# Transformer block: head-mixing linear attention, MLP, and pooled top-two expert mixture

A Trainium2 kernel in raw Bass, and a series of changes to it. Each change is traced through the code, then its result is given.

The kernel cuts 8192 tokens into 16 tiles of 512 and software-pipelines the stages `L`, `D1`, `D2`, `B`, `A1`, `A2`, `C`, `E` and `F` over them, with `G` computing the expert gate once per batch. The sync queue moves data through DRAM scratch, the tensor engine fills the PSUM banks `pt`, `pq` and `ps`, the scalar and vector engines empty them, and Pool does powers and residual adds. Every engine replays the same `walk`, and each `wait` call takes a semaphore count computed by `at` from the per-stage increments in `INC`, starting from the `"P"` entries. Tiles of `x_sb`, `x2_sb` and `zT` live in rings of four slots, while `feat`, `hid` and `ot` are reused under several names. The closing wait on `out_stored` covers all 16 stores.

## The inputs

The reference program's inputs, by name, type and shape:

~~~text
L0_attn_q_x: float32 [4, 2048, 256]
L0_attn_ln1_w: float32 [256]
L0_attn_ln1_b: float32 [256]
L0_attn_wq: float32 [256, 256]
L0_attn_bq: float32 [256]
L0_attn_wk: float32 [256, 256]
L0_attn_bk: float32 [256]
L0_attn_wv: float32 [256, 256]
L0_attn_bv: float32 [256]
L0_attn_wo: float32 [256, 256]
L0_attn_bo: float32 [256]
L0_attn_ln2_w: float32 [256]
L0_attn_ln2_b: float32 [256]
L0_attn_fc_w: float32 [256, 1024]
L0_attn_fc_b: float32 [1024]
L0_attn_proj_w: float32 [1024, 256]
L0_attn_proj_b: float32 [256]
L0_ffn_gate_w: float32 [8, 256]
L0_ffn_gate_b: float32 [8]
L0_ffn_expert_w: float32 [8, 256, 256]
L0_ffn_expert_b: float32 [8, 256]
~~~

## The kernel

This version passes the check below.

~~~python
import numpy as np
from contextlib import ExitStack
import concourse.bass as bass
from concourse import mybir
BATCH, SEQ, D = 4, 2048, 256
H, HD = 16, 16
MLP = 4 * D
E = 8
P = 128
NC = D // P
NM = MLP // P
T = 512
SUB = T // P
TILES = BATCH * SEQ // T
PER_BATCH = SEQ // T
RING = 4
NQ = 4
QT = T // NQ
TB = 4
GG = QT // TB
RG = 8
ROUNDS = GG // RG
EPS = 1e-5
DEN_EPS = 1e-6
LAG = {"L": 0, "D1": 0, "D2": 0, "B": 1, "A1": 2, "A2": 2, "C": 2, "E": 2, "F": 6}
FULL = ["L", "A1", "F", "A2", "B", "D1", "C", "D2", "E"]
INC = {
    "pt_full0": {"P": 1, "D2": 1, "B": 2, "C": 1, "E": 1, "F": 1, "G": 1},
    "pt_free0": {"P": 1, "D2": 1, "B": 2, "C": 1, "E": 1, "F": 1, "G": 1},
    "pt_full1": {"D2": 1, "B": 2, "C": 1, "E": 1, "F": 1},
    "pt_free1": {"D2": 1, "B": 2, "C": 1, "E": 1, "F": 1},
    "pq_full0": {"D2": 3, "B": 2, "A2": 1, "C": 5, "F": E},
    "pq_free0": {"D2": 3, "B": 2, "A2": 1, "C": 5, "F": E},
    "pq_full1": {"D2": 3, "B": 2, "A2": 1, "C": 5, "F": E},
    "pq_free1": {"D2": 3, "B": 2, "A2": 1, "C": 5, "F": E},
    "ps_full0": {"B": 4}, "ps_free0": {"B": 4},
    "ps_full1": {"B": 4}, "ps_free1": {"B": 4},
    "x_in": {"L": 16},
    "var_ready": {"D1": 1, "A2": 1, "C": 1},
    "rstd_ready": {"D1": 1, "A2": 1, "C": 1},
    "xhat_ready": {"D1": 1},
    "exp_ready": {"D2": 4},
    "feat_ready": {"D2": 4},
    "q_out": {"D2": 16}, "k_out": {"D2": 16}, "v_out": {"D2": 16},
    "q_in": {"D2": 64}, "k_in": {"D2": 64}, "v_in": {"D2": 128},
    "nd_out": {"B": 128}, "nd_in": {"B": 32},
    "attnT_ready": {"A1": 1},
    "y_ready": {"A2": 1}, "yb_ready": {"A2": 1}, "s_ready": {"A2": 1},
    "h_ready": {"A2": 1},
    "z_ready": {"C": 1},
    "pool_ready": {"G": 1}, "logit_ready": {"G": 1}, "gexp_ready": {"G": 1},
    "acc_ready": {"F": 2 * E},
    "out_stored": {"F": 16},
    "dve_chain": {"D1": 2, "A1": 2, "A2": 2, "C": 2, "G": 7},
    "pool_chain": {"A2": 1},
}
class Place:
    def __init__(self, stage, i, base, rates):
        self.stage, self.i, self.base, self.rates = stage, i, base, rates
        self.t = i - LAG[stage] if stage in LAG else None
    def at(self, name, more=0):
        value = self.base.get(name, 0) + more
        for index, rate in self.rates:
            if rate.get(name, 0):
                value = index * rate[name] + value
        return value
def total(stages):
    out = {}
    for name, by in INC.items():
        out[name] = sum(by.get(s, 0) for s in stages)
    return out
def plus(a, b, times=1):
    return {k: a.get(k, 0) + times * b.get(k, 0) for k in INC}
def walk(eng, run):
    base = total(["P"])
    def stages(names, i, rates):
        nonlocal base
        for s in names:
            run(Place(s, i, base, rates))
            base = plus(base, total([s]))
    def loop(lo, hi, names):
        nonlocal base
        rate = total(names)
        at = base
        with eng.Fori(0, hi - lo) as k:
            stages(names, k + lo, [(k, rate)])
        base = plus(at, rate, hi - lo)
    def drop(*out):
        return [s for s in FULL if s not in out]
    stages(["L", "D1", "D2"], 0, [])
    stages(["L", "B", "D1", "D2"], 1, [])
    loop(2, 6, drop("F"))
    at, rate, epoch = base, total(FULL), plus(total(["G"]), total(FULL), PER_BATCH)
    with eng.Fori(0, 2) as e:
        stages(["G"], 0, [(e, epoch)])
        with eng.Fori(0, PER_BATCH) as k:
            stages(FULL, e * PER_BATCH + k + 6, [(e, epoch), (k, rate)])
    base = plus(at, epoch, 2)
    stages(["G"], 0, [])
    loop(14, 16, FULL)
    stages(drop("L", "D1", "D2"), 16, [])
    stages(drop("L", "B", "D1", "D2"), 17, [])
    stages(["G"], 0, [])
    loop(18, 22, ["F"])
def build(nc, x, wqkv, wo, fcw, pjw, gw, ew, cols, rows, ident_d, mask_d, out):
    f32 = mybir.dt.float32
    ALU = mybir.AluOpType
    ACT = mybir.ActivationFunctionType
    AX = mybir.AxisListType.X
    ctx = ExitStack()
    with ctx:
        def sb(name, shape):
            return ctx.enter_context(nc.sbuf_tensor(name, shape, f32))
        def sem(name):
            return ctx.enter_context(nc.semaphore(name))
        w_qkv = sb("w_qkv", [P, 3, NC, D])
        w_o = sb("w_o", [P, NC, D])
        w_fc = sb("w_fc", [P, NC, MLP])
        w_pj = sb("w_pj", [P, NM, D])
        w_g = sb("w_g", [P, NC, E])
        w_e = sb("w_e", [P, E, NC, D])
        NCOL = 2 * 4 + 3 * NC + NM + E * NC
        col = sb("col", [P, NCOL])
        ln1w, ln1b, ln2w, ln2b = (col[:, NC * n:NC * (n + 1)] for n in range(4))
        b_qkv = col[:, 8:8 + 3 * NC]
        b_fc = col[:, 8 + 3 * NC:8 + 3 * NC + NM]
        b_e = col[:, 8 + 3 * NC + NM:NCOL]
        row = sb("row", [P, 2 * D + E])
        ident = sb("ident", [P, P])
        mask = sb("mask", [P, TB * H])
        mhalf = sb("mhalf", [P, 2 * SUB])
        x_sb = sb("x_sb", [P, RING, SUB, D])
        x2_sb = sb("x2_sb", [P, RING, SUB, D])
        zT = sb("zT", [P, RING, NC, T])
        pooled = sb("pooled", [P, NC, RING])
        mv1 = sb("mv1", [P, RING, SUB, 2])
        rs1 = sb("rs1", [P, RING, 2, SUB])
        stat = sb("stat", [P, SUB, 6])
        mv = sb("mv", [P, SUB, 2])
        var2 = sb("var2", [P, 2, SUB])
        rs = sb("rs", [P, SUB])
        xhat = sb("xhat", [P, SUB, D])
        hn = sb("hn", [P, SUB, D])
        z = sb("z", [P, SUB, D])
        xhT = sb("xhT", [P, NC, T])
        hT = sb("hT", [P, NC, T])
        expb = sb("expb", [P, 2, T])
        relub = sb("relub", [P, 2, T])
        feat = sb("feat", [P, 3, NC, T])
        out_sb = feat[:, 0].rearrange("p c t -> p (c t)").rearrange("p (s d) -> p s d", d=D)
        acc = feat[:, 1]
        ge = feat[:, 2]
        hid = sb("hid", [P, NM, T])
        qd = hid[:, 0:4].rearrange("p a b -> p (a b)").rearrange("p (h t) -> p h t", t=QT)
        kd = hid[:, 4:8].rearrange("p a b -> p (a b)").rearrange("p (h t) -> p h t", t=QT)
        vd = sb("vd", [P, 2, H, QT // 2])
        vb = sb("vb", [P, 2 * GG, 64])
        am = sb("am", [P, 2, 2, RG * 64])
        ot = sb("ot", [P, H, QT])
        nd = ot[:, :, :].rearrange("p h t -> p (h t)").rearrange("p (n c t) -> p n c t", n=2, c=NC)
        attnT = sb("attnT", [P, NC, T])
        x1 = sb("x1", [P, SUB, D])
        s_sb = sb("s_sb", [P, SUB, D])
        pb128 = sb("pb128", [P, NC, P])
        held_at = sb("held_at", [P, 1])
        g8 = sb("g8", [P, 6, E])
        gs = sb("gs", [P, 4])
        pt = [ctx.enter_context(nc.psum_tensor(f"pt{n}", [P, 512], f32)) for n in range(2)]
        pq = [ctx.enter_context(nc.psum_tensor(f"pq{n}", [P, 512], f32)) for n in range(2)]
        ps = [[ctx.enter_context(nc.psum_tensor(f"ps{n}{p}", [P, 512], f32)) for p in range(2)] for n in range(2)]
        qkv_dram = [nc.dram_tensor(f"scratch_{n}", (D, T), f32, kind="Internal").ap() for n in "qkv"]
        nd_dram = nc.dram_tensor("scratch_nd", (2, D, T), f32, kind="Internal").ap()
        S = {name: sem(name) for name in INC}
        w_in = [sem(f"w_in{n}") for n in range(10)]
        fold_done = sem("fold_done")
        const_done = sem("const_done")
        x_t = x.rearrange("(n s p) d -> n p s d", s=SUB, p=P)
        out_t = out.rearrange("(n s p) d -> n p s d", s=SUB, p=P)
        block = ctx.enter_context(nc.Block())
        held = sem("held")
        def waiter(eng, own=False):
            def wait(name, value):
                if not isinstance(value, int) or value > 0:
                    eng.wait_ge(S[name], value)
                    if own and not isinstance(value, int):
                        eng.sem_inc(held, 1)
            return wait
        @block.sync
        def _(sp):
            wait = waiter(sp, own=True)
            for n, (dst, src) in enumerate([
                (ident[:, :], ident_d), (col[:, :], cols), (w_qkv[:, :, :, :], wqkv), (row[:, :], rows),
                (mask[:, :], mask_d), (w_fc[:, :, :], fcw), (w_o[:, :, :], wo), (w_pj[:, :, :], pjw),
                (w_g[:, :, :], gw), (w_e[:, :, :, :], ew),
            ]):
                sp.dma_start(dst, src).then_inc(w_in[n], 16)
            def run(p):
                at = p.at
                if p.stage == "L":
                    wait("xhat_ready", at("xhat_ready"))
                    sp.dma_start(x_sb[:, p.t % RING], x_t[p.t]).then_inc(S["x_in"], 16)
                if p.stage == "D2":
                    for n, c in enumerate("qkv"):
                        wait(f"{c}_in", at(f"{c}_in"))
                        if n < 2:
                            wait("feat_ready", at("feat_ready", 2 * n + 2))
                        else:
                            for b in range(2):
                                wait(f"pq_free{b}", at(f"pq_free{b}", 3))
                        sp.dma_start(qkv_dram[n].rearrange("(c p) t -> p c t", p=P),
                                     feat[:, n]).then_inc(S[f"{c}_out"], 16)
                    wait("pq_full1", at("pq_full1"))
                    for n, (c, dst) in enumerate((("q", qd), ("k", kd))):
                        wait(f"{c}_out", at(f"{c}_out", 16))
                        src = qkv_dram[n].rearrange("(h d) t -> d h t", d=HD)
                        for q in range(NQ):
                            sp.dma_start(dst[32 * q:32 * q + HD], src[:, :, QT * q:QT * (q + 1)]).then_inc(S[f"{c}_in"], 16)
                    wait("v_out", at("v_out", 16))
                    if isinstance(p.t, int) and p.t == 0:
                        sp.wait_ge(const_done, 5)
                    for j in range(NQ):
                        src = qkv_dram[2].rearrange("(h d) (p b j t) -> p j b d h t", d=HD, p=2, b=2, j=2)
                        for b in range(2):
                            sp.dma_start(vd[32 * j:32 * j + HD, b], src[j // 2, j % 2, b]).then_inc(S["v_in"], 16)
                if p.stage == "B":
                    for b in range(2):
                        wait(f"pq_free{b}", at(f"pq_free{b}", ROUNDS // 2))
                    for q in range(NQ):
                        for n in range(2):
                            sp.dma_start(nd_dram[n].rearrange("(h e) t -> e h t", e=HD)[:, :, QT * q:QT * (q + 1)],
                                         ot[32 * q + HD * n:32 * q + HD * (n + 1)]).then_inc(S["nd_out"], 16)
                    wait("nd_out", at("nd_out", 128))
                    for n in range(2):
                        sp.dma_start(nd[:, n], nd_dram[n].rearrange("(c p) t -> p c t", p=P)).then_inc(S["nd_in"], 16)
                if p.stage == "F":
                    for u in range(2):
                        wait(f"pt_free{u}", at(f"pt_free{u}", 1))
                    sp.dma_start(out_t[p.t], out_sb).then_inc(S["out_stored"], 16)
            walk(sp, run)
            sp.wait_ge(S["out_stored"], 16 * TILES)
        @block.gpsimd
        def _(pool):
            wait = waiter(pool)
            nc.gpsimd.memset(mhalf[:, :], -0.5).then_inc(const_done, 1)
            nc.gpsimd.memset(vd[:, :, :, :], 0.0).then_inc(const_done, 1)
            nc.gpsimd.memset(vb[:, :, :], 0.0).then_inc(const_done, 1)
            pool.wait_ge(const_done, 3)
            nc.gpsimd.memset(vb[0:64, :, HD:2 * HD], 1.0).then_inc(const_done, 1)
            nc.gpsimd.memset(vb[64:128, :, 32 + HD:32 + 2 * HD], 1.0).then_inc(const_done, 1)
            pool.wait_ge(const_done, 5)
            pool.wait_ge(w_in[3], 16)
            def rows_of(lo):
                return row[:, lo:lo + D].unsqueeze(1).broadcast_to([P, SUB, D])
            def run(p):
                at = p.at
                if p.stage == "D1":
                    wait("var_ready", at("var_ready", 1))
                    nc.gpsimd.tensor_tensor(rs1[:, p.t % RING], var2[:, :, :],
                                            mhalf[:, :].rearrange("p (a s) -> p a s", a=2), ALU.pow).then_inc(S["rstd_ready"], 1)
                if p.stage == "A2":
                    wait("xhat_ready", at("xhat_ready"))
                    nc.gpsimd.tensor_tensor(s_sb[:, :, :], x_sb[:, p.t % RING], rows_of(D), ALU.add).then_inc(S["pool_chain"], 1)
                    wait("y_ready", at("y_ready", 1))
                    nc.gpsimd.tensor_tensor(x1[:, :, :], x1[:, :, :], rows_of(0), ALU.add).then_inc(S["yb_ready"], 1)
                    wait("var_ready", at("var_ready", 1))
                    nc.gpsimd.tensor_tensor(rs[:, :], var2[:, 0], mhalf[:, 0:SUB], ALU.pow).then_inc(S["rstd_ready"], 1)
                    for u in range(2):
                        wait(f"pq_free{u}", at(f"pq_free{u}", 1))
                    wait("pool_chain", at("pool_chain", 1))
                    nc.gpsimd.tensor_tensor(s_sb[:, :, :], s_sb[:, :, :], x1[:, :, :], ALU.add).then_inc(S["s_ready"], 1)
                if p.stage == "C":
                    wait("var_ready", at("var_ready", 1))
                    nc.gpsimd.tensor_tensor(rs[:, :], var2[:, 0], mhalf[:, 0:SUB], ALU.pow).then_inc(S["rstd_ready"], 1)
            walk(pool, run)
        @block.scalar
        def _(act):
            wait = waiter(act)
            act.wait_ge(fold_done, 1)
            def run(p):
                at = p.at
                if p.stage == "D2":
                    for c in range(NC):
                        wait(f"pt_full{c}", at(f"pt_full{c}", 1))
                        nc.scalar.activation(xhT[:, c], pt[c][:, :], ACT.Identity).then_inc(S[f"pt_free{c}"], 1)
                    wait("acc_ready", at("acc_ready"))
                    for j in range(3 * NC):
                        wait(f"pq_full{j % 2}", at(f"pq_full{j % 2}", j // 2 + 1))
                        if j < 2 * NC:
                            wait("feat_ready", at("feat_ready", max(j - 1, 0)))
                            nc.scalar.activation(expb[:, j % 2], pq[j % 2][:, :], ACT.Exp,
                                                 bias=b_qkv[:, j:j + 1]).then_inc(S["exp_ready"], 1)
                        else:
                            if j == 2 * NC:
                                wait("v_out", at("v_out"))
                            dst = feat[:, 2, j % 2].rearrange("p (q j t g) -> p j q t g", q=NQ, j=2, t=TB)
                            src = pq[j % 2][:, :].rearrange("p (q t j g) -> p j q t g", q=NQ, j=2, t=TB)
                            for half in range(2):
                                last = nc.scalar.activation(dst[:, half], src[:, half], ACT.Identity,
                                                            bias=b_qkv[:, j:j + 1])
                            last.then_inc(S[f"pq_free{j % 2}"], 1)
                if p.stage == "B":
                    if isinstance(p.t, int) and p.t == 0:
                        act.wait_ge(const_done, 5)
                    for u in range(4):
                        wait(f"pt_full{u % 2}", at(f"pt_full{u % 2}", u // 2 + 1))
                        src = pt[u % 2][:, :].rearrange("p (g j e) -> p j g e", g=4, j=NQ)
                        dst = vb[:, :, :].rearrange("p (j g) e -> p j g e", j=NQ)[:, :, 4 * u:4 * u + 4]
                        for b in range(2):
                            last = nc.scalar.activation(dst[64 * b:64 * b + 64, :, :, 32 * b:32 * b + HD],
                                                        src[64 * b:64 * b + 64, :, :, 0:HD], ACT.Identity)
                        last.then_inc(S[f"pt_free{u % 2}"], 1)
                    wait("attnT_ready", at("attnT_ready"))
                    for r in range(ROUNDS):
                        wait(f"pq_full{r % 2}", at(f"pq_full{r % 2}", r // 2 + 1))
                        dst = ot[:, :, :].rearrange("p h (t g) -> p g h t", t=TB)[:, RG * r:RG * (r + 1)]
                        src = pq[r % 2][:, :].rearrange("p (g h t) -> p g h t", g=RG, h=H)
                        nc.scalar.activation(dst, src, ACT.Identity).then_inc(S[f"pq_free{r % 2}"], 1)
                if p.stage == "C":
                    for c in range(NC):
                        wait(f"pt_full{c}", at(f"pt_full{c}", 1))
                        nc.scalar.activation(hT[:, c], pt[c][:, :], ACT.Identity).then_inc(S[f"pt_free{c}"], 1)
                    for m in range(NM):
                        wait(f"pq_full{m % 2}", at(f"pq_full{m % 2}", m // 2 + 1))
                        nc.scalar.activation(hid[:, m], pq[m % 2][:, :], ACT.Gelu,
                                             bias=b_fc[:, m:m + 1]).then_inc(S[f"pq_free{m % 2}"], 1)
                if p.stage == "E":
                    for c in range(NC):
                        wait(f"pt_full{c}", at(f"pt_full{c}", 1))
                        nc.scalar.activation(zT[:, p.t % RING, c], pt[c][:, :], ACT.Identity,
                                             accum_out=pooled[:, c, bass.ds(p.t % RING, 1)]).then_inc(S[f"pt_free{c}"], 1)
                if p.stage == "G":
                    wait("logit_ready", at("logit_ready", 1))
                    nc.scalar.activation(g8[:, 3], g8[:, 2], ACT.Exp).then_inc(S["gexp_ready"], 1)
                if p.stage == "F":
                    wait("v_out", at("v_out"))
                    for j in range(2 * E):
                        wait(f"pq_full{j % 2}", at(f"pq_full{j % 2}", j // 2 + 1))
                        wait("acc_ready", at("acc_ready", max(j - 1, 0)))
                        nc.scalar.activation(ge[:, j % 2], pq[j % 2][:, :], ACT.Gelu,
                                             bias=b_e[:, j:j + 1]).then_inc(S[f"pq_free{j % 2}"], 1)
            walk(act, run)
        @block.vector
        def _(dve):
            wait = waiter(dve)
            dve.wait_ge(w_in[1], 16)
            dve.wait_ge(S["pt_full0"], 1)
            nc.vector.tensor_tensor(col[:, 8:8 + 3 * NC + NM], col[:, 8:8 + 3 * NC + NM],
                                    pt[0][:, 0:3 * NC + NM], ALU.add).then_inc(S["pt_free0"], 1)
            for n in range(3):
                for c in range(NC):
                    nc.vector.tensor_scalar(w_qkv[:, n, c], w_qkv[:, n, c], ln1w[:, c:c + 1], None, ALU.mult)
            for c in range(NC):
                last = nc.vector.tensor_scalar(w_fc[:, c], w_fc[:, c], ln2w[:, c:c + 1], None, ALU.mult)
            last.then_inc(fold_done, 1)
            dve.wait_ge(w_in[3], 16)
            dve.wait_ge(w_in[4], 16)
            dve.wait_ge(const_done, 5)
            def run(p):
                at = p.at
                links = [0]
                def link(ins):
                    links[0] += 1
                    ins.then_inc(S["dve_chain"], 1)
                    wait("dve_chain", at("dve_chain", links[0]))
                def transposed():
                    wait("pt_free0", at("pt_free0"))
                    wait("pt_free1", at("pt_free1"))
                def hold():
                    nc.vector.memset(held_at[:, :], 0.0)
                def stats(src, into):
                    hold()
                    for s in range(SUB):
                        last = nc.vector.bn_stats(stat[:, s], src[:, s])
                    link(last)
                    hold()
                    for s in range(SUB):
                        last = nc.vector.bn_aggr(into[:, s], stat[:, s])
                    link(last)
                def normed(dst, src, mean, rstd):
                    for s in range(SUB):
                        last = nc.vector.tensor_scalar(dst[:, s], src[:, s], mean(s), rstd(s), ALU.subtract, ALU.mult)
                    return last
                if p.stage in ("D1", "A2"):
                    slot = p.t % RING
                    m1 = mv1[:, slot]
                    r1 = rs1[:, slot]
                if p.stage == "D1":
                    wait("x_in", at("x_in"))
                    stats(x_sb[:, slot], mv)
                    nc.vector.tensor_copy(m1, mv[:, :, :])
                    nc.vector.tensor_scalar(var2[:, 0], mv[:, :, 1], 1.0 + EPS, EPS * EPS, ALU.mult, ALU.add)
                    nc.vector.tensor_scalar(var2[:, 1], mv[:, :, 1], EPS, None, ALU.add).then_inc(S["var_ready"], 1)
                    wait("rstd_ready", at("rstd_ready", 1))
                    transposed()
                    normed(xhat, x_sb[:, slot], lambda s: m1[:, s, 0:1], lambda s: r1[:, 0, s:s + 1]).then_inc(S["xhat_ready"], 1)
                if p.stage == "D2":
                    wait("out_stored", at("out_stored"))
                    for j in range(2 * NC):
                        if j % NC == 0:
                            c = "qk"[j // NC]
                            wait(f"{c}_out", at(f"{c}_out"))
                        wait("exp_ready", at("exp_ready", j + 1))
                        nc.vector.tensor_scalar(relub[:, j % 2], pq[j % 2][:, :], b_qkv[:, j:j + 1], 0.0,
                                                ALU.add, ALU.max).then_inc(S[f"pq_free{j % 2}"], 1)
                        wait(f"pq_free{j % 2}", at(f"pq_free{j % 2}", j // 2 + 1))
                        nc.vector.scalar_tensor_tensor(feat[:, j // NC, j % NC], expb[:, j % 2], 1.0, relub[:, j % 2],
                                                       ALU.min, ALU.add).then_inc(S["feat_ready"], 1)
                if p.stage == "B":
                    for r in range(ROUNDS):
                        if r >= 2:
                            wait(f"pq_full{r % 2}", at(f"pq_full{r % 2}", (r - 2) // 2 + 1))
                        for h in range(2):
                            wait(f"ps_full{r % 2}", at(f"ps_full{r % 2}", 2 * (r // 2) + h + 1))
                            nc.vector.tensor_tensor(am[:, r % 2, h].rearrange("p (g n) -> p g n", g=RG),
                                                    ps[r % 2][h][:, :].rearrange("p (g n) -> p g n", g=RG),
                                                    mask[:, :].unsqueeze(1).broadcast_to([P, RG, TB * H]),
                                                    ALU.mult).then_inc(S[f"ps_free{r % 2}"], 1)
                if p.stage == "A1":
                    wait("nd_in", at("nd_in"))
                    link(nc.vector.tensor_scalar(nd[:, 1], nd[:, 1], DEN_EPS, None, ALU.add))
                    link(nc.vector.reciprocal(nd[:, 1], nd[:, 1]))
                    nc.vector.tensor_tensor(attnT[:, :, :], nd[:, 0], nd[:, 1], ALU.mult).then_inc(S["attnT_ready"], 1)
                if p.stage == "A2":
                    wait("s_ready", at("s_ready"))
                    normed(x1, x_sb[:, slot], lambda s: m1[:, s, 0:1], lambda s: r1[:, 1, s:s + 1]).then_inc(S["y_ready"], 1)
                    wait("yb_ready", at("yb_ready", 1))
                    for u in range(2):
                        wait(f"pq_full{u}", at(f"pq_full{u}", 1))
                        o = x1[:, 2 * u:2 * u + 2].rearrange("p s d -> p (s d)")
                        nc.vector.tensor_tensor(o, o, pq[u][:, :], ALU.add).then_inc(S[f"pq_free{u}"], 1)
                    wait("pq_free1", at("pq_free1", 1))
                    stats(x1, mv)
                    nc.vector.tensor_scalar(var2[:, 0], mv[:, :, 1], EPS, None, ALU.add).then_inc(S["var_ready"], 1)
                    wait("rstd_ready", at("rstd_ready", 1))
                    transposed()
                    normed(hn, x1, lambda s: mv[:, s, 0:1], lambda s: rs[:, s:s + 1]).then_inc(S["h_ready"], 1)
                if p.stage == "C":
                    wait("s_ready", at("s_ready"))
                    x2 = x2_sb[:, p.t % RING]
                    for u in range(2):
                        wait(f"pq_full{u}", at(f"pq_full{u}", 5))
                        nc.vector.tensor_tensor(x2[:, 2 * u:2 * u + 2], pq[u][:, :].rearrange("p (s d) -> p s d", d=D),
                                                s_sb[:, 2 * u:2 * u + 2], ALU.add).then_inc(S[f"pq_free{u}"], 1)
                    wait("pq_free1", at("pq_free1", 5))
                    stats(x2, mv)
                    nc.vector.tensor_scalar(var2[:, 0], mv[:, :, 1], EPS, None, ALU.add).then_inc(S["var_ready"], 1)
                    wait("rstd_ready", at("rstd_ready", 1))
                    transposed()
                    normed(z, x2, lambda s: mv[:, s, 0:1], lambda s: rs[:, s:s + 1]).then_inc(S["z_ready"], 1)
                if p.stage == "G":
                    transposed()
                    link(nc.vector.reduce_sum(gs[:, 0:NC], pooled[:, :, :], AX))
                    for c in range(NC):
                        last = nc.vector.tensor_copy(pb128[:, c], gs[:, c:c + 1].broadcast_to([P, P]))
                    last.then_inc(S["pool_ready"], 1)
                    wait("pt_full0", at("pt_full0", 1))
                    link(nc.vector.scalar_tensor_tensor(g8[:, 0], pt[0][:, 0:E], 1.0 / SEQ, row[:, 2 * D:2 * D + E],
                                                        ALU.mult, ALU.add))
                    hold()
                    link(nc.vector.max(g8[:, 1], g8[:, 0]))
                    nc.vector.tensor_scalar(g8[:, 2], g8[:, 0], g8[:, 1, 0:1], None, ALU.subtract).then_inc(S["logit_ready"], 1)
                    link(nc.vector.tensor_scalar(g8[:, 4], g8[:, 0], g8[:, 1, 1:2], None, ALU.is_ge))
                    wait("gexp_ready", at("gexp_ready", 1))
                    link(nc.vector.tensor_tensor(g8[:, 3], g8[:, 3], g8[:, 4], ALU.mult))
                    link(nc.vector.reduce_sum(gs[:, 2:3], g8[:, 3], AX))
                    link(nc.vector.reciprocal(gs[:, 3:4], gs[:, 2:3]))
                    nc.vector.tensor_scalar(g8[:, 5], g8[:, 3], gs[:, 3:4], None, ALU.mult).then_inc(S["pt_free0"], 1)
                if p.stage == "F":
                    wait("pt_free0", at("pt_free0"))
                    wait("k_out", at("k_out"))
                    for j in range(2 * E):
                        e, m = j // 2, j % 2
                        wait(f"pq_free{m}", at(f"pq_free{m}", e + 1))
                        if e == 0:
                            ins = nc.vector.tensor_scalar(acc[:, m], ge[:, m], g8[:, 5, 0:1], None, ALU.mult)
                        else:
                            wait("acc_ready", at("acc_ready", j - 1))
                            ins = nc.vector.scalar_tensor_tensor(acc[:, m], ge[:, m], g8[:, 5, e:e + 1], acc[:, m],
                                                                 ALU.mult, ALU.add)
                        ins.then_inc(S["acc_ready"], 1)
                    wait("q_out", at("q_out"))
                    wait("out_stored", at("out_stored"))
                    for u in range(2):
                        wait(f"pt_full{u}", at(f"pt_full{u}", 1))
                        nc.vector.tensor_tensor(out_sb[:, 2 * u:2 * u + 2], pt[u][:, :].rearrange("p (s d) -> p s d", d=D),
                                                x2_sb[:, p.t % RING, 2 * u:2 * u + 2], ALU.add).then_inc(S[f"pt_free{u}"], 1)
            walk(dve, run)
        @block.tensor
        def _(pe):
            wait = waiter(pe)
            for n in (0, 1, 2, 5):
                pe.wait_ge(w_in[n], 16)
            for n in range(3 * NC + NM):
                for c in range(NC):
                    if n < 3 * NC:
                        w, b = w_qkv[:, n // NC, c, P * (n % NC):P * (n % NC + 1)], ln1b[:, c:c + 1]
                    else:
                        w, b = w_fc[:, c, P * (n - 3 * NC):P * (n - 3 * NC + 1)], ln2b[:, c:c + 1]
                    last = nc.tensor.matmul(pt[0][:, n:n + 1], w, b, start=(c == 0), stop=(c == NC - 1))
            last.then_inc(S["pt_full0"], 1)
            pe.wait_ge(fold_done, 1)
            for n in range(6, 10):
                pe.wait_ge(w_in[n], 16)
            def run(p):
                at = p.at
                def bank_q(n, k):
                    wait(f"pq_free{n}", at(f"pq_free{n}", k))
                def transposes(src):
                    for c in range(NC):
                        wait(f"pt_free{c}", at(f"pt_free{c}"))
                        for s in range(SUB):
                            last = nc.tensor.transpose(pt[c][:, P * s:P * (s + 1)], src[:, s, P * c:P * (c + 1)], ident[:, :])
                        last.then_inc(S[f"pt_full{c}"], 1)
                def copied(k):
                    for c in range(2):
                        wait(f"pt_free{c}", at(f"pt_free{c}", k))
                if p.stage == "D2":
                    wait("xhat_ready", at("xhat_ready"))
                    transposes(xhat)
                    copied(1)
                    for j in range(3 * NC):
                        bank_q(j % 2, j // 2)
                        for c in range(NC):
                            last = nc.tensor.matmul(pq[j % 2][:, :], w_qkv[:, j // NC, c, P * (j % NC):P * (j % NC + 1)],
                                                    xhT[:, c], start=(c == 0), stop=(c == NC - 1))
                        last.then_inc(S[f"pq_full{j % 2}"], 1)
                if p.stage == "B":
                    wait("v_in", at("v_in"))
                    for u in range(4):
                        wait(f"pt_free{u % 2}", at(f"pt_free{u % 2}", u // 2))
                        for g in range(4):
                            last = nc.tensor.transpose(pt[u % 2][:, P * g:P * (g + 1)],
                                                       vd[:, :, :, :].rearrange("p b h t -> p (b h t)")[:, 4 * u + g::GG // 2], ident[:, :])
                        last.then_inc(S[f"pt_full{u % 2}"], 1)
                    wait("q_in", at("q_in"))
                    wait("k_in", at("k_in"))
                    def weighted(r):
                        wait(f"ps_free{r % 2}", at(f"ps_free{r % 2}", 2 * (r // 2) + 2))
                        bank_q(r % 2, r // 2)
                        for g in range(RG):
                            for h in range(2):
                                last = nc.tensor.matmul(pq[r % 2][64 * h:64 * h + 64, 64 * g:64 * g + 64],
                                                        vb[:, GG * h + RG * r + g], am[:, r % 2, h, 64 * g:64 * g + 64],
                                                        start=True, stop=True)
                        last.then_inc(S[f"pq_full{r % 2}"], 1)
                    def block_of(src, q, gg):
                        return src[q:q + HD].rearrange("d h t -> d (h t)")[:, gg::GG]
                    for r in range(ROUNDS):
                        wait(f"ps_free{r % 2}", at(f"ps_free{r % 2}", 2 * (r // 2)))
                        for h in range(2):
                            for g in range(RG):
                                gg = RG * r + g
                                for b in range(2):
                                    q = 32 * (2 * h + b)
                                    last = nc.tensor.matmul(ps[r % 2][h][64 * b:64 * b + 64, 64 * g:64 * g + 64],
                                                            block_of(kd, q, gg), block_of(qd, q, gg),
                                                            start=True, stop=True)
                            last.then_inc(S[f"ps_full{r % 2}"], 1)
                        if r == 1:
                            copied(2)
                        if r >= 1:
                            weighted(r - 1)
                    weighted(ROUNDS - 1)
                if p.stage == "A2":
                    wait("attnT_ready", at("attnT_ready"))
                    for u in range(2):
                        bank_q(u, 0)
                        for s in range(2):
                            for c in range(NC):
                                lo = P * (2 * u + s)
                                last = nc.tensor.matmul(pq[u][:, D * s:D * (s + 1)], attnT[:, c, lo:lo + P], w_o[:, c],
                                                        start=(c == 0), stop=(c == NC - 1))
                        last.then_inc(S[f"pq_full{u}"], 1)
                if p.stage == "C":
                    wait("h_ready", at("h_ready"))
                    transposes(hn)
                    copied(1)
                    for m in range(NM):
                        bank_q(m % 2, m // 2)
                        for c in range(NC):
                            last = nc.tensor.matmul(pq[m % 2][:, :], w_fc[:, c, P * m:P * (m + 1)], hT[:, c],
                                                    start=(c == 0), stop=(c == NC - 1))
                        last.then_inc(S[f"pq_full{m % 2}"], 1)
                    bank_q(0, NM // 2)
                    bank_q(1, NM // 2)
                    for u in range(2):
                        bank_q(u, 4)
                        for s in range(2):
                            for m in range(NM):
                                lo = P * (2 * u + s)
                                last = nc.tensor.matmul(pq[u][:, D * s:D * (s + 1)], hid[:, m, lo:lo + P], w_pj[:, m],
                                                        start=(m == 0), stop=(m == NM - 1))
                        last.then_inc(S[f"pq_full{u}"], 1)
                if p.stage == "E":
                    wait("z_ready", at("z_ready"))
                    transposes(z)
                if p.stage == "G":
                    wait("pool_ready", at("pool_ready", 1))
                    wait("pt_free0", at("pt_free0"))
                    for c in range(NC):
                        last = nc.tensor.matmul(pt[0][:, 0:E], pb128[:, c], w_g[:, c], start=(c == 0), stop=(c == NC - 1))
                    last.then_inc(S["pt_full0"], 1)
                if p.stage == "F":
                    copied(0)
                    for j in range(2 * E):
                        e, m = j // 2, j % 2
                        bank_q(m, e)
                        for c in range(NC):
                            last = nc.tensor.matmul(pq[m][:, :], w_e[:, e, c, P * m:P * (m + 1)], zT[:, p.t % RING, c],
                                                    start=(c == 0), stop=(c == NC - 1))
                        last.then_inc(S[f"pq_full{m}"], 1)
                    wait("acc_ready", at("acc_ready", 2 * E))
                    for u in range(2):
                        wait(f"pt_free{u}", at(f"pt_free{u}"))
                        for s in range(2):
                            for m in range(NC):
                                lo = P * (2 * u + s)
                                last = nc.tensor.transpose(pt[u][:, D * s + P * m:D * s + P * (m + 1)],
                                                           acc[:, m, lo:lo + P], ident[:, :])
                        last.then_inc(S[f"pt_full{u}"], 1)
            walk(pe, run)
def kernel(**inputs):
    import concourse.bacc as bacc
    from concourse.bass_utils import run_bass_kernel_spmd
    get = {k.replace("L0_", ""): np.asarray(v) for k, v in inputs.items()}
    def chunks(w):
        return np.moveaxis(w.reshape(-1, P, *w.shape[1:]), 1, 0)
    arrays = {
        "x": get["attn_q_x"].reshape(BATCH * SEQ, D),
        "wqkv": np.stack([chunks(get["attn_w" + n]) for n in "qkv"], 1),
        "wo": chunks(get["attn_wo"]),
        "fcw": chunks(get["attn_fc_w"]),
        "pjw": chunks(get["attn_proj_w"]),
        "gw": chunks(get["ffn_gate_w"].T),
        "ew": np.stack([chunks(w.T) for w in get["ffn_expert_w"]], 1),
        "cols": np.concatenate([chunks(get[n]) for n in (
            "attn_ln1_w", "attn_ln1_b", "attn_ln2_w", "attn_ln2_b", "attn_bq", "attn_bk", "attn_bv", "attn_fc_b")]
            + [chunks(b) for b in get["ffn_expert_b"]], 1),
        "rows": np.tile(np.concatenate([get["attn_bo"], get["attn_proj_b"], get["ffn_gate_b"]])[None], (P, 1)),
        "ident": np.eye(P, dtype=np.float32),
        "mask": (np.arange(P)[:, None] % TB == np.arange(TB * H)[None] % TB).astype(np.float32),
    }
    nc = bacc.Bacc("TRN2", target_bir_lowering=False, num_devices=1)
    maps, args = {}, []
    for name, a in arrays.items():
        a = np.ascontiguousarray(a)
        maps[f"in_{name}"] = a
        args.append(nc.dram_tensor(f"in_{name}", a.shape, mybir.dt.from_np(a.dtype), kind="ExternalInput").ap())
    out = nc.dram_tensor("out", (BATCH * SEQ, D), mybir.dt.float32, kind="ExternalOutput").ap()
    build(nc, *args, out)
    r = run_bass_kernel_spmd(nc, [maps], core_ids=[0])
    return r.results[0]["out"].reshape(BATCH, SEQ, D)
~~~

## The check

Each version is built for the chip and then run in the instruction-level simulator with its race detector on. The run must end, and the outputs must be finite and agree with the reference within bounds. A version can fail by a data race (a PSUM bank conflict among them), a semaphore race, a deadlock, NaN or inf, wrong values, a read of memory that it has not written, or a refusal by the build. The simulator fills memory that was never written with NaN and refuses most reads of bytes that still belong to an earlier tile.

## Change 1, to the kernel above

~~~diff
--- before.py
+++ after.py
@@ -249,6 +249,9 @@
             nc.gpsimd.memset(vb[64:128, :, 32 + HD:32 + 2 * HD], 1.0).then_inc(const_done, 1)
             pool.wait_ge(const_done, 5)
             pool.wait_ge(w_in[3], 16)
+            pool.sem_inc(S["s_ready"], 1)
+            pool.sem_inc(S["acc_ready"], 1)
+            pool.sem_inc(S["out_stored"], 16)
             def rows_of(lo):
                 return row[:, lo:lo + D].unsqueeze(1).broadcast_to([P, SUB, D])
             def run(p):
~~~

The change makes the Pool queue raise `s_ready` by 1, `acc_ready` by 1 and `out_stored` by 16 before its `walk`, with `INC` as it was. Two things are to be checked: whether the `s_ready` wait in `C` holds the vector engine's read of `s_sb` until Pool's last add for that tile, and whether the `acc_ready` waits in `F` keep each `ge` half until it is read.

`at("s_ready")` in `C` already counts that tile's `A2`, so the first `C` waits for 1, which Pool's early increment supplies. At indices 2 to 15 `D1` lies between: the vector engine's `wait("rstd_ready", at("rstd_ready", 1))` needs Pool's `D1` power, queued behind the last `s_sb` add. By the Trainium skill (GPSIMD Engine Reference) each core finishes its share before the next instruction, and completion needs all eight cores, so the add is done. At indices 16 and 17 `D1` is dropped and the `s_sb` read is unordered, which is a fault.

The first `F`, at index 6, meets an earlier one. The scalar engine's Gelu at j = 2 rewrites `ge[:, 0]`, a part of `feat`. Its `wait("acc_ready", at("acc_ready", max(j - 1, 0)))` asks for 1, meant as the vector engine's j = 0 read of `ge[:, m]`; Pool's increment already meets it. Its `pq_full0` wait leads back, through `bank_q(m, e)`, to the scalar engine's own j = 0 increment. The write can overtake the read: a data race.

Verdict: it fails with a data race.

Result: the version failed with a data race.

~~~text
RaceCondition: Single-core race (core 0)
WRITE(feat) without proper synchronization with prior op READ(feat) which is DVE instruction #379, but this WRITE is only synchronized with DVE instructions through #375.
Prior Instruction I-2491 : DVE TensorScalarPtr wait:S[pq_free0]>=R[DVE_tmp_2488] out=[dt.float32@feat_set+1024:[[3072, 128], [1, 512]]] in=[dt.float32@feat_set+2048:[[3072, 128], [1, 512]], dt.float32@g8_set+40:[[48, 128], [1, 1]]] op0=AluOpType.mult reverse0=False op1=AluOpType.bypass reverse1=False apply_transpose=False is_tensor_scalar_addr=False is_scalar_tensor_tensor=False is_tensor_tensor_scan=False negate_second_output=False  update:S[acc_ready]++1
[cut]
~~~

## Change 2, to the kernel above

~~~diff
--- before.py
+++ after.py
@@ -45,12 +45,12 @@
     "q_in": {"D2": 64}, "k_in": {"D2": 64}, "v_in": {"D2": 128},
     "nd_out": {"B": 128}, "nd_in": {"B": 32},
     "attnT_ready": {"A1": 1},
-    "y_ready": {"A2": 1}, "yb_ready": {"A2": 1}, "s_ready": {"A2": 1},
+    "y_ready": {"A2": 1}, "yb_ready": {"A2": 1}, "s_ready": {"P": 1, "A2": 1},
     "h_ready": {"A2": 1},
     "z_ready": {"C": 1},
     "pool_ready": {"G": 1}, "logit_ready": {"G": 1}, "gexp_ready": {"G": 1},
-    "acc_ready": {"F": 2 * E},
-    "out_stored": {"F": 16},
+    "acc_ready": {"P": 1, "F": 2 * E},
+    "out_stored": {"P": 16, "F": 16},
     "dve_chain": {"D1": 2, "A1": 2, "A2": 2, "C": 2, "G": 7},
     "pool_chain": {"A2": 1},
 }
@@ -237,7 +237,7 @@
                         wait(f"pt_free{u}", at(f"pt_free{u}", 1))
                     sp.dma_start(out_t[p.t], out_sb).then_inc(S["out_stored"], 16)
             walk(sp, run)
-            sp.wait_ge(S["out_stored"], 16 * TILES)
+            sp.wait_ge(S["out_stored"], 16 * (TILES + 1))
         @block.gpsimd
         def _(pool):
             wait = waiter(pool)
@@ -249,6 +249,9 @@
             nc.gpsimd.memset(vb[64:128, :, 32 + HD:32 + 2 * HD], 1.0).then_inc(const_done, 1)
             pool.wait_ge(const_done, 5)
             pool.wait_ge(w_in[3], 16)
+            pool.sem_inc(S["s_ready"], 1)
+            pool.sem_inc(S["acc_ready"], 1)
+            pool.sem_inc(S["out_stored"], 16)
             def rows_of(lo):
                 return row[:, lo:lo + D].unsqueeze(1).broadcast_to([P, SUB, D])
             def run(p):
~~~

The change makes Pool raise `s_ready`, `acc_ready` and `out_stored` before its `walk`, adds matching `"P"` entries to `INC`, and raises the closing `out_stored` wait by 16. Two things are to be checked: whether every wait on these semaphores, the closing one included, counts Pool's increment exactly once, and whether Pool's increment of `out_stored` is ordered before the first store's increments.

`walk` starts from `base = total(["P"])`, and loops add only `rate` and `epoch`, built from stage lists without `"P"`. Each `at` value thus carries `s_ready` 1, `acc_ready` 1 and `out_stored` 16 once. Pool adds the same amounts once, after waits that only its own memsets and the `row` load must meet. The scalar engine's first `acc_ready` wait, in `D2`, is now at 1 and the vector engine's first `s_ready` wait, in `A2`, is at 1, both met by Pool. `F` runs 8 times in the epoch loops, 2 at indices 14 and 15, 2 at 16 and 17, and 4 at the end. Those 16 stores give 256, and Pool's 16 makes 272, equal to `16 * (TILES + 1)`.

At tile 0 the vector engine's `D2` waits for `out_stored` at 16. The sync queue reaches its first store only past that `D2`, whose `feat_ready` wait needs increments below the vector engine's wait. Only Pool's 16 can open it, so Pool's increment precedes every store's.

Verdict: it passes the check.

Result: the version passed the check.

## Change 3, to the kernel above

~~~diff
--- before.py
+++ after.py
@@ -182,12 +182,10 @@
             def wait(name, value):
                 if not isinstance(value, int) or value > 0:
                     eng.wait_ge(S[name], value)
-                    if own and not isinstance(value, int):
-                        eng.sem_inc(held, 1)
             return wait
         @block.sync
         def _(sp):
-            wait = waiter(sp, own=True)
+            wait = waiter(sp)
             for n, (dst, src) in enumerate([
                 (ident[:, :], ident_d), (col[:, :], cols), (w_qkv[:, :, :, :], wqkv), (row[:, :], rows),
                 (mask[:, :], mask_d), (w_fc[:, :, :], fcw), (w_o[:, :, :], wo), (w_pj[:, :, :], pjw),
@@ -197,7 +195,9 @@
             def run(p):
                 at = p.at
                 if p.stage == "L":
+                    wait("s_ready", at("s_ready"))
                     wait("xhat_ready", at("xhat_ready"))
+                    sp.sem_inc(held, 1)
                     sp.dma_start(x_sb[:, p.t % RING], x_t[p.t]).then_inc(S["x_in"], 16)
                 if p.stage == "D2":
                     for n, c in enumerate("qkv"):
~~~

The change removes the `held` increment after each register-valued sync wait, and in `L` adds a wait on `s_ready` and one `held` increment before the load. Two things are to be checked: whether each `dma_start` in `D2`, `B` and `F` stays behind all its register-valued waits, and whether the waits in `L` order the `x_sb` load after its slot's last readers without a circular wait.

`held` is raised on the sync queue and no line waits for it, so its count orders nothing. Each `wait` still emits `eng.wait_ge(S[name], value)` ahead of the transfer it guards: `pq_free0` and `pq_free1` before the `ot` transfers in `B`, `pt_free0` and `pt_free1` before the store in `F`, `feat_ready` or the two `pq_free` waits before the `feat` transfers in `D2`. By the Trainium skill (DMA: Bandwidth & Descriptors) a semaphore wait is served on the issuing sequencer before dispatch, so each `dma_start` stays behind its waits.

In `L`, tile t overwrites the slot of tile t − 4, last read in `A2` at index t − 2. `at("s_ready")` counts the `A2` stages of indices 2 to t − 1, so it is t − 2 and includes that tile. Pool raises `s_ready` after its own `x_sb` read and after `y_ready`, which follows the vector engine's read. `xhat_ready` at t covers the `D1` reads. Both counts name only stages earlier in `walk`, whose transfers the sync queue has already issued, so no circle forms.

Verdict: it passes the check.

Result: the version passed the check.
